# A change to a kernel

A Trainium2 kernel in Tile for eight cores. Each change is traced through the code before it is run; then its result is given, and at the end why.

## The reference

~~~python
import numpy as np
import jax
import jax.numpy as jnp
def _softmax(x, axis=-1):
    return jax.nn.softmax(x, axis=axis)
def _gelu(x):
    return jax.nn.gelu(x, approximate=True)
def _silu(x):
    return jax.nn.silu(x)
def _sigmoid(x):
    return jax.nn.sigmoid(x)
def _layernorm(x, axis=-1, eps=1e-05):
    m = jnp.mean(x, axis=axis, keepdims=True)
    v = jnp.var(x, axis=axis, keepdims=True)
    return (x - m) / jnp.sqrt(v + eps)
def _scatter_add(tgt, idx, src, axis=0):
    return tgt.at[idx].add(src)
def _segment_sum(src, seg, n):
    return jax.ops.segment_sum(src, seg, n)
kernel_name = 'mk_macaron_d1_jaxref_r2_fcdcc5'
def setup_float32(seed: int=0):
    np.random.seed(seed)
    _w = jnp.asarray
    def _L0_attn_setup():
        import jax, jax.numpy as jnp
        import numpy as np
        import math
        B, T, D, H = (2, 1024, 512, 16)
        DH = D // H
        def _rope_tensor(t, dh):
            pos = jnp.arange(t, dtype=jnp.float32)
            angles = pos[:, None] / 10000.0 ** (jnp.arange(0, dh, 2, dtype=jnp.float32) / dh)
            rope = jnp.stack([jnp.cos(angles), jnp.sin(angles)], axis=-1).reshape(t, dh)
            return rope
        def _rotate(x):
            return jnp.stack([-x[..., 1::2], x[..., 0::2]], axis=-1).reshape(x.shape)
        key = jax.random.key(0)
        k1, k2, k3 = jax.random.split(key, 3)
        x = jax.random.normal(k1, (B, T, D), dtype=jnp.float32)
        Wqkv = jax.random.normal(k2, (3 * D, D), dtype=jnp.float32) * 0.02
        bqkv = jnp.zeros((3 * D,), dtype=jnp.float32)
        Wproj = jax.random.normal(k3, (D, D), dtype=jnp.float32) * 0.02
        bproj = jnp.zeros((D,), dtype=jnp.float32)
        return {'x': x, 'Wqkv': Wqkv, 'bqkv': bqkv, 'Wproj': Wproj, 'bproj': bproj}
    _L0_attn_in = _L0_attn_setup()
    def _L0_ffn_setup():
        import jax, jax.numpy as jnp
        import numpy as np
        D_MODEL = 512
        M = 64
        INNER = 16
        key = jax.random.key(0)
        ks = jax.random.split(key, 9)
        def init(k, shape, fan_in):
            bound = 1.0 / np.sqrt(fan_in)
            return jax.random.uniform(k, shape, jnp.float32, -bound, bound)
        x = jax.random.normal(ks[0], (16, 2048, D_MODEL), dtype=jnp.float32)
        Win = init(ks[1], (D_MODEL, M), D_MODEL)
        bin_ = init(ks[2], (M,), D_MODEL)
        W1 = init(ks[3], (M, INNER), 1)
        b1 = init(ks[4], (M, INNER), 1)
        W2 = init(ks[5], (M, INNER), INNER)
        b2 = init(ks[6], (M,), INNER)
        Wout = init(ks[7], (M, D_MODEL), M)
        bout = init(ks[8], (D_MODEL,), M)
        return {'x': x, 'Win': Win, 'bin_': bin_, 'W1': W1, 'b1': b1, 'W2': W2, 'b2': b2, 'Wout': Wout, 'bout': bout}
    _L0_ffn_in = _L0_ffn_setup()
    _d = {'L0_attn_x': _L0_attn_in['x'], 'L0_attn_Wqkv': _L0_attn_in['Wqkv'], 'L0_attn_bqkv': _L0_attn_in['bqkv'], 'L0_attn_Wproj': _L0_attn_in['Wproj'], 'L0_attn_bproj': _L0_attn_in['bproj'], 'L0_ffn_Win': _L0_ffn_in['Win'], 'L0_ffn_bin_': _L0_ffn_in['bin_'], 'L0_ffn_W1': _L0_ffn_in['W1'], 'L0_ffn_b1': _L0_ffn_in['b1'], 'L0_ffn_W2': _L0_ffn_in['W2'], 'L0_ffn_b2': _L0_ffn_in['b2'], 'L0_ffn_Wout': _L0_ffn_in['Wout'], 'L0_ffn_bout': _L0_ffn_in['bout']}
    _x0 = _d['L0_attn_x']
    _d['L0_attn_x'] = jax.random.normal(jax.random.fold_in(jax.random.key(0), 1), (4, 2048, 512), dtype=_x0.dtype)
    del _x0
    return _d
def reference_float32(L0_attn_x, L0_attn_Wqkv, L0_attn_bqkv, L0_attn_Wproj, L0_attn_bproj, L0_ffn_Win, L0_ffn_bin_, L0_ffn_W1, L0_ffn_b1, L0_ffn_W2, L0_ffn_b2, L0_ffn_Wout, L0_ffn_bout):
    def _L0_attn_ref(x, Wqkv, bqkv, Wproj, bproj):
        import jax, jax.numpy as jnp
        import numpy as np
        import math
        B, T, D, H = (2, 1024, 512, 16)
        DH = D // H
        def _rope_tensor(t, dh):
            pos = jnp.arange(t, dtype=jnp.float32)
            angles = pos[:, None] / 10000.0 ** (jnp.arange(0, dh, 2, dtype=jnp.float32) / dh)
            rope = jnp.stack([jnp.cos(angles), jnp.sin(angles)], axis=-1).reshape(t, dh)
            return rope
        def _rotate(x):
            return jnp.stack([-x[..., 1::2], x[..., 0::2]], axis=-1).reshape(x.shape)
        b, t, d = x.shape
        qkv = x @ Wqkv.T + bqkv
        qkv = qkv.reshape(b, t, H, 3 * DH).transpose(0, 2, 1, 3)
        q, k, v = jnp.split(qkv, 3, axis=-1)
        rope = _rope_tensor(t, DH)
        q = q * rope + _rotate(q) * (1.0 - rope)
        k = k * rope + _rotate(k) * (1.0 - rope)
        att = jnp.einsum('bhtd,bhsd->bhts', q, k) * (1.0 / math.sqrt(DH))
        causal = jnp.tril(jnp.ones((t, t), dtype=bool))
        att = jnp.where(causal, att, -jnp.inf)
        att = jax.nn.softmax(att, axis=-1)
        y = jnp.einsum('bhts,bhsd->bhtd', att, v)
        y = y.transpose(0, 2, 1, 3).reshape(b, t, d)
        return y @ Wproj.T + bproj
    def _L0_ffn_ref(x, Win, bin_, W1, b1, W2, b2, Wout, bout):
        import jax, jax.numpy as jnp
        import numpy as np
        D_MODEL = 512
        M = 64
        INNER = 16
        s = jnp.einsum('btd,dm->btm', x, Win) + bin_
        h = jax.nn.relu(s[..., None] * W1 + b1)
        g = jnp.einsum('btmh,mh->btm', h, W2) + b2
        out = jnp.einsum('btm,md->btd', g, Wout) + bout
        return out
    x = L0_attn_x
    x = x + 0.5 * _L0_ffn_ref(_layernorm(x, axis=-1), L0_ffn_Win, L0_ffn_bin_, L0_ffn_W1, L0_ffn_b1, L0_ffn_W2, L0_ffn_b2, L0_ffn_Wout, L0_ffn_bout)
    x = x + _L0_attn_ref(_layernorm(x, axis=-1), L0_attn_Wqkv, L0_attn_bqkv, L0_attn_Wproj, L0_attn_bproj)
    x = x + 0.5 * _L0_ffn_ref(_layernorm(x, axis=-1), L0_ffn_Win, L0_ffn_bin_, L0_ffn_W1, L0_ffn_b1, L0_ffn_W2, L0_ffn_b2, L0_ffn_Wout, L0_ffn_bout)
    return x
_drawn_inputs = setup_float32
def setup_float32(seed=0):
    import zlib
    import numpy as np
    out = dict(_drawn_inputs(seed))
    spreads = {'L0_attn_bqkv': (0.0, 0.1), 'L0_attn_bproj': (0.0, 0.1)}
    factors = {'L0_ffn_bin_': 8.0}
    for name, (base, spread) in spreads.items():
        noise = np.random.default_rng([zlib.crc32(name.encode()), seed]).standard_normal(out[name].shape)
        drawn = base * np.exp(spread * noise) if base else spread * noise
        out[name] = jnp.asarray(drawn.astype(out[name].dtype))
    for name, factor in factors.items():
        out[name] = (out[name] * factor).astype(out[name].dtype)
    return out
def setup_inputs():
    return {k: jnp.asarray(v).astype(jnp.bfloat16) for k, v in setup_float32(0).items()}
def reference(**inputs):
    out = reference_float32(**{k: v.astype(jnp.float32) for k, v in inputs.items()})
    return jax.tree.map(lambda v: v.astype(jnp.bfloat16), out)
~~~

## The kernel

This version passes the check below. Parts that the changes do not touch are left out, as marked.

~~~python
import ml_dtypes
import numpy as np
from concourse import mybir
from concourse.libnrt import (
    TRN2_NUM_CORES_PER_NODE,
    PhysicalAddress,
    get_dma_mask_from_physical,
    logical_to_physical_core_id,
)
F32 = mybir.dt.float32
BF16 = mybir.dt.bfloat16
ACT = mybir.ActivationFunctionType
OP = mybir.AluOpType
POOL = mybir.EngineType.Pool
D = 512
H = 16
DH = 32
NG = 4
NQ = 4
CW = 256
LT = 1024
VW = 33
S_BUFS = 3
W_BUFS = 1
def input_shard_spec():
    return {"L0_attn_x": (("core_a", "core_b"), None, None)}
def _tables():
    d = np.arange(DH)
    c = np.arange(LT)
    rope = np.zeros((2, 128, 2, LT), np.float32)
    mask = np.zeros((2, 128, 2, 64), np.float32)
    i = np.arange(64)
    for r in range(2):
        t = 128 * (c // 64) + 64 * r + c % 64
        ang = t[None, :] / 10000.0 ** ((d - d % 2)[:, None] / DH)
        tab = np.where((d % 2)[:, None] == 0, np.cos(ang), np.sin(ang))
        rope[r, :, 0] = np.tile(tab, (4, 1))
# ... lines 38 to 45 stand in the diff
        rot[k, k + 1] = 1.0
    ones = np.zeros((128, 128), np.float32)
    ones[0] = 1.0
    const = np.stack([np.eye(128, dtype=np.float32), rot, ones], 1)
    return (x.astype(ml_dtypes.bfloat16) for x in (rope, mask, const))
def kernel(tc, ins, outs):
    nc = tc.nc
    ins = {k: v[tuple(slice(None) for _ in v.shape)] for k, v in ins.items()}
    x_in = ins["L0_attn_x"]
    out = outs[0][:, :, :]
    rope_np, mask_np, const_np = _tables()
    rope_d = nc.inline_tensor(rope_np, name="rope_tab")
    mask_d = nc.inline_tensor(mask_np, name="mask_tab")
    const_d = nc.inline_tensor(const_np, name="const_tab")
    nc.scalar.preload_act_table_set("natural_log_exp_and_others")
    from contextlib import ExitStack
    with ExitStack() as es:
        cp = es.enter_context(tc.sbuf_pool(name="cp", bufs=1))
# ... lines 64 to 72 stand in the diff
        recv = [
            nc.dram_tensor(f"recv{q}", [4, 512, D], BF16)[:, :, :] for q in range(NQ)
        ]
        shared = [t[:] for t in (*krecv, *vE, *vO)] + recv
        cc = es.enter_context(
            tc.collective(
                replica_groups=[list(range(8))], shared_outs=shared, sems=2 * NQ
            )
# ... lines 81 to 157 stand in the diff
            pattern=[[-1, 64], [0, 16]],
            compare_op=OP.is_equal,
            fill=0.0,
# ... lines 161 to 170 stand in the diff
        nc.gpsimd.affine_select(
            gw[:, :, 0:64],
            w2c[:].unsqueeze(2).broadcast_to([128, 8, 64]),
            pattern=[[128, 8], [-16, 64]],
            compare_op=OP.is_ge,
            fill=0.0,
            base=0,
            channel_multiplier=1,
        )
        nc.gpsimd.affine_select(
            gw[:, :, 0:64],
            gw[:, :, 0:64],
            pattern=[[-128, 8], [16, 64]],
            compare_op=OP.is_ge,
            fill=0.0,
            base=15,
            channel_multiplier=-1,
# ... lines 188 to 201 stand in the diff
                nc.vector.tensor_copy(dst, src)
        pb = bank()
        for k in range(2):
            nc.tensor.matmul(
                pb[:, k : k + 1], lhsT=brow[:, 1536 + 128 * k : 1664 + 128 * k],
                rhs=onesrow[0:1, 0:1], start=True, stop=True, skip_group_check=True,
            )
        bias_f = cp.tile([128, 2], F32, name="bias_f")
        nc.vector.tensor_copy(bias_f[:], pb[:, 0:2])
        bias_s, bias_g = bias_f[:, 0:1], bias_f[:, 1:2]
        bqk = cp.tile([128, 2, NG], F32, name="bqk")
# ... lines 213 to 219 stand in the diff
                    pb[:, k : k + 1], lhsT=brow[:, 128 * k : 128 * k + 128],
# ... lines 221 to 232 stand in the diff
                    for e in range(3):
                        nc.tensor.transpose(
                            p[:, 128 * e : 128 * e + 128],
                            wq_sb[:, 3 * g + e, 128 * kd : 128 * kd + 128],
                            ident,
                        )
                    evac(
                        wt[:, :, kd, 128 * g : 128 * g + 128].rearrange(
                            "p c (h d) -> p h c d", h=4
# ... lines 242 to 247 stand in the diff
                for k in range(4):
                    nc.tensor.transpose(
                        p[:, 128 * k : 128 * k + 128],
                        wpr_sb[:, k, 128 * kd : 128 * kd + 128],
                        ident,
                    )
                evac(wpt[:, kd, :], p[:, 0:512])
                yield
        def layernorm_t(src, xT):
            st = wp.tile([128, 2, 6], F32, name="st")
            mv = wp.tile([128, 2, 2], F32, name="mv")
            rs = wp.tile([128, 2], F32, name="rs")
# ... lines 260 to 266 stand in the diff
            for j in range(2):
                nc.vector.tensor_scalar(
                    xh[:, j], src[:, j], mv[:, j, 0:1], rs[:, j : j + 1],
                    op0=OP.subtract, op1=OP.mult,
                )
            yield
            for j in range(2):
                p = bank(BF16)
                for kd in range(4):
                    nc.tensor.transpose(
                        p[:, 128 * kd : 128 * kd + 128],
                        xh[:, j, 128 * kd : 128 * kd + 128],
                        ident,
                    )
                evac(
                    xT[:, :, 128 * j : 128 * j + 128],
                    p[:, 0:512].rearrange("p (k c) -> p k c", k=4),
                )
                yield
        def ffn(xT, res, dst):
            p = bank()
            for kd in range(4):
                nc.tensor.matmul(
                    p[:, 0:CW], lhsT=win[:, kd, :], rhs=xT[:, kd, :],
                    start=kd == 0, stop=kd == 3,
                )
            sT = wp.tile([128, CW], BF16, name="sT")
# ... lines 294 to 310 stand in the diff
                yield
            p = bank()
            for k in range(8):
                nc.tensor.matmul(
# ... lines 315 to 333 stand in the diff
        vown = [cp.tile([128, 2, H, VW], BF16, name=f"vown{q}") for q in range(NQ)]
        kall = [cp.tile([128, NG, 4, 128], BF16, name=f"kall{q}") for q in range(NQ)]
        for q in range(NQ):
# ... lines 337 to 402 stand in the diff
            kdst = krecv[q][:].rearrange("p g c -> p (g c)")
            vsrc = vown[q][:].rearrange("p j h e -> p (j h e)")
            for arm in tc.SwitchCoreId([POOL], n=NODE):
                peer = int(arm) ^ 1
                pa = PhysicalAddress.from_phys(peer)
                m = get_dma_mask_from_physical(int(arm), peer)
                for dst, src in (
                    (kdst, ksrc),
                    (vE[q][64:128].rearrange("p j e -> p (j e)"), vsrc[0:64]),
                    (vO[q][0:64].rearrange("p j e -> p (j e)"), vsrc[64:128]),
                ):
                    cc.remote_dma(
                        dst, src, remote_sem=cc.sems[q], pid=pa.pnc, routing_id=pa.rid,
                        dma_engine_mask=m,
                    )
            nc.sync.dma_start(
                out=vE[q][0:64].rearrange("p j e -> p (j e)"), in_=vsrc[0:64]
            )
            nc.sync.dma_start(
                out=vO[q][64:128].rearrange("p j e -> p (j e)"), in_=vsrc[64:128]
            )
        def kcopy(q, own):
            for a in range(2):
                dst = kall[q][:].rearrange("p g (j a) s -> p g j a s", a=2)[:, :, :, a]
                src = kT[q] if own else krecv[q]
                src = src[:].rearrange("p g (j a i) -> p g j a i", j=2, a=2)[:, :, :, a]
                lo = 64 * (a if own else 1 - a)
                nc.vector.tensor_copy(dst[:, :, :, lo : lo + 64], src)
        def arrive(q):
            cc.wait_inc(
                cc.sems[q], 48, acquire=[krecv[q][:], vE[q][:], vO[q][:]]
            )
            kcopy(q, False)
        SC = DH ** -0.5
        pidx = [0]
        def units(q):
            res = []
            for i in range(2 * q):
                res.append([(2 * i, 0, 256, 0), (2 * i + 1, 0, 256, 256)])
            m = 4 * q
            res.append([(m + 1, 64, 192, 0), (m, 0, 256, 192)])
            res.append([(m + 3, 192, 64, 0), (m + 2, 128, 128, 64)])
            return res
        ysb = {}
        rden = {}
        def vblock(m, h):
            t = vE if m % 2 == 0 else vO
            return t[m // 4][:, (m % 4) // 2, VW * h : VW * h + VW]
        def scores(q, g, u):
# ... lines 452 to 458 stand in the diff
                        tiles[h // 2][:, h % 2, off : off + w],
                        lhsT=kall[m // 4][32 * h : 32 * h + 32, g, m % 4, :],
                        rhs=qT[q][32 * h : 32 * h + 32, g, c0 : c0 + w],
                        start=True, stop=True,
                    )
            for pr in range(2):
                nc.scalar.activation(
# ... lines 466 to 485 stand in the diff
            for vi, v in enumerate(us):
                for si, (m, c0, w, off) in enumerate(v):
                    for tt in range(2):
                        if c0 < 128 * tt + 128:
                            n_last[tt] = (vi, si)
            for si, (m, c0, w, off) in enumerate(u):
                for tt in range(2):
                    lo = 128 * tt - c0
                    if lo + 128 <= 0:
                        continue
                    for h in range(4):
                        if lo >= 0:
                            st = pt[:, h, 64 + off + lo : 64 + off + lo + 128]
                        else:
                            st = pt[:, h, 0:128]
                        nc.tensor.matmul(
                            acc[:, tt, h, :], lhsT=st, rhs=vblock(m, 4 * g + h),
                            start=tt not in first, stop=n_last[tt] == (ui, si),
                            skip_group_check=True,
                        )
                    first.add(tt)
            if ui == len(us) - 1:
                rd = rden[q][:, g]
                nc.vector.reciprocal(rd, acc[:, :, :, 32:33])
                nc.vector.tensor_tensor(
                    ysb[q][:].rearrange("p t (h d) -> p t h d", h=H)[
                        :, :, 4 * g : 4 * g + 4, :
                    ],
                    acc[:, :, :, 0:32], rd.broadcast_to([128, 2, 4, 32]), op=OP.mult,
                )
        def post(q):
            y = ysb[q]
            yT = wp.tile([128, 4, CW], BF16, name="yT")
            for j in range(2):
                p = bank(BF16)
                for kd in range(4):
                    nc.tensor.transpose(
                        p[:, 128 * kd : 128 * kd + 128],
                        y[:, j, 128 * kd : 128 * kd + 128], ident,
                    )
                nc.vector.tensor_copy(
                    yT[:, :, 128 * j : 128 * j + 128],
                    p[:, 0:512].rearrange("p (k c) -> p k c", k=4),
# ... lines 529 to 548 stand in the diff
            yield from ffn(xT, x2, o)
            gather(q, o)
        ov = out.rearrange("b (q j a w i) d -> b w q a i j d", q=NQ, j=2, a=2, w=2, i=64)
        def gather(q, o):
            sem = cc.sems[NQ + q]
            for arm in tc.SwitchCoreId([POOL], n=4 * NODE):
                me = int(arm) % NODE
                first = arm.logical - arm.logical % 8
                rank = arm.logical % 8
                peer = logical_to_physical_core_id(first, arm.node_id_4, trn_type="TRN2") % NODE
                if rank:
                    pa = PhysicalAddress.from_phys(peer)
                    dst = recv[q][rank // 2].rearrange(
                        "(j a w i) d -> w a i j d", j=2, a=2, w=2
                    )[rank % 2]
                    for a in range(2):
                        cc.remote_dma(
                            dst[a], o[64 * a : 64 * a + 64], remote_sem=sem, pid=pa.pnc,
                            routing_id=pa.rid, dma_engine_mask=masks8(me, peer),
# ... lines 568 to 570 left out
            with tc.If(pid == 0):
                part = recv[q][0].rearrange("(j a w i) d -> w a i j d", j=2, a=2, w=2)[1]
                for a in range(2):
                    pa_ = slice(64 * a, 64 * a + 64)
# ... lines 575 to 588 left out
        for q in range(NQ):
            ysb[q] = cp.tile([128, 2, D], BF16, name=f"ysb{q}")
            rden[q] = cp.tile([128, NG, 2, 4, 1], F32, name=f"rden{q}")
        x1T = {}
        def prework_a(q):
            xT = wp.tile([128, 4, CW], BF16, name="xT")
            yield from layernorm_t(xt[q], xT)
            yield from ffn(xT, xt[q], x1[q])
            x1T[q] = wp.tile([128, 4, CW], BF16, name="x1T")
            yield from layernorm_t(x1[q], x1T[q])
        def prework_k(q):
            yield from qk(q, x1T[q], 1, kT[q])
            yield from vproj(q, x1T[q])
            kcopy(q, True)
            send(q)
        def prework_q(q):
            yield from qk(q, x1T[q], 0, qT[q])
            arrive(q)
        def drain(gen):
            for _ in gen:
                pass
        def prework(q):
# ... lines 611 to 627 stand in the diff
            nc.gpsimd.memset(t[:, :, 0:64], 0.0)
        steps = []
        for q in range(NQ):
            us = units(q)
            for g in range(NG):
                for ui in range(len(us)):
                    steps.append((q, g, ui, us))
        jobs = {
            0: [prework(2)],
            1: [],
            2: [prework(3), post(0)],
            3: [post(1), post(2)],
        }
        need = {2: [], 3: []}
        queue = []
        def slot():
            while queue:
                try:
                    next(queue[0])
# ... lines 647 to 672 stand in the diff
    return bass.ds(start, size)
~~~

## The check

Each version is built for the chip and then run in the instruction-level simulator with its race detector on. The run must end, and the outputs must be finite and agree with the reference within bounds. A version can fail by a data race, a semaphore race, a deadlock, NaN or inf, wrong values, a read of memory that it has not written, or a refusal by the build. The simulator fills memory that was never written with NaN and refuses most reads of bytes that still belong to an earlier tile. Tile gives a tile its slot at its first write; tiles of one tag take their slots in the order in which the code first writes them, while other ready work may be reordered; a deadlock over slots is found when the kernel is built. The race detector takes semaphore waits and drains, with what follows from them, as order. Queue order serves between TensorE's matmuls and transposes, except in the row-tile case below; on another engine it does not order a compute instruction's write after an earlier compute instruction's read, whatever the distance. It also counts as data races, when nothing orders them, two engines on one PSUM bank and 32-partition quadrant, reads included; two matmuls from different row tiles of one tiling mode into one bank and quadrant; and two Pool instructions in which different Q7 cores both read or both write the same 16 partitions, the cores being counted from each operand's start partition. A wait on an engine's compute instruction covers its earlier compute instructions. Most reads of SBUF or PSUM bytes last written under another tensor's name are refused, padding included.

## Change 1, to the kernel above

~~~diff
--- before.py
+++ after.py
@@ -38,8 +38,8 @@
         rope[r, :, 1] = np.tile(1.0 - tab, (4, 1))
         own = (i[:, None] <= i[None, :]).astype(np.float32)
         other = np.full((64, 64), float(r))
-        mask[r, 0:64, 0], mask[r, 64:128, 0] = own, other
-        mask[r, 0:64, 1], mask[r, 64:128, 1] = other, own
+        mask[r, 0:64, 0], mask[r, 64:128, 0] = other, own
+        mask[r, 0:64, 1], mask[r, 64:128, 1] = own, other
     rot = np.zeros((128, 128), np.float32)
     for k in range(0, 128, 2):
         rot[k + 1, k] = -1.0
@@ -64,9 +64,7 @@
         wp = es.enter_context(tc.sbuf_pool(name="wp", bufs=2))
         early_stack = ExitStack()
         ep = early_stack.enter_context(tc.sbuf_pool(name="ep", bufs=1))
-        ps_s = es.enter_context(tc.psum_pool(name="ps_s", bufs=S_BUFS))
-        ps_a = es.enter_context(tc.psum_pool(name="ps_a", bufs=1))
-        ps_w = es.enter_context(tc.psum_pool(name="ps_w", bufs=W_BUFS))
+        ps_e = early_stack.enter_context(tc.psum_pool(name="ps_e", bufs=8))
         krecv = [cp.tile([128, NG, CW], BF16, name=f"krecv{q}") for q in range(NQ)]
         vE = [cp.tile([128, 2, H * VW], BF16, name=f"vE{q}") for q in range(NQ)]
         vO = [cp.tile([128, 2, H * VW], BF16, name=f"vO{q}") for q in range(NQ)]
@@ -81,77 +79,82 @@
         )
         pid = nc.sync.partition_id()
         r = pid % 2
+        ENG = mybir.EngineType
+        es.enter_context(
+            tc.manual_schedule(
+                engines={ENG.PE, ENG.Activation, ENG.DVE, ENG.Pool, ENG.SP}
+            )
+        )
         const = cp.tile([128, 3, 128], BF16, name="const")
         ident, rotp, onesrow = const[:, 0, :], const[:, 1, :], const[:, 2, :]
-        xv = x_in[0].rearrange("(q j a w i) d -> w a i q j d", q=NQ, j=2, a=2, w=2, i=64)
+        xv = x_in[0].rearrange("(n a w i) d -> w a i n d", n=2 * NQ, a=2, w=2, i=64)
         xall = cp.tile([128, NQ, 2, D], BF16, name="xall")
         xt = [xall[:, q] for q in range(NQ)]
-        for qs in (slice(0, 1), slice(1, NQ)):
+        win = cp.tile([128, 4, 128], BF16, name="win")
+        w1 = cp.tile([64, 16], BF16, name="w1")
+        w2r = cp.tile([8, 128], BF16, name="w2r")
+        brow = ep.tile([1, 1792], BF16, name="brow")
+        exw = cp.tile([128, 8 * 128], BF16, name="exw")
+        gw = cp.tile([128, 8, 128], BF16, name="gw")
+        wout = cp.tile([128, D], BF16, name="wout")
+        bprow = cp.tile([128, D], BF16, name="bprow")
+        wq_sb = ep.tile([128, 12, D], BF16, name="wq_sb")
+        wpr_sb = ep.tile([128, 4, D], BF16, name="wpr_sb")
+        rope = cp.tile([128, 2, LT], BF16, name="rope")
+        mask = cp.tile([128, 2, 64], BF16, name="mask")
+        eps = cp.tile([128, 1], F32, name="eps")
+        def load_x(lo, hi):
             for a in range(2):
-                for q in range(NQ)[qs]:
-                    nc.sync.dma_start(
-                        out=xall[64 * a : 64 * a + 64, q],
-                        in_=xv[bass_ds(r, 1), a, :, q].rearrange("w i j d -> (w i) j d"),
-                    )
-            if qs.start == 0:
-                nc.scalar.dma_start(out=const[:], in_=const_d[:, :, :])
-                win = cp.tile([128, 4, 128], BF16, name="win")
-                nc.gpsimd.memset(win[:, :, 64:128], 0.0)
-                nc.scalar.dma_start(
-                    out=win[:, :, 0:64],
-                    in_=ins["L0_ffn_Win"].rearrange("(k p) m -> p k m", p=128),
-                )
-                w1 = cp.tile([64, 16], BF16, name="w1")
-                nc.scalar.dma_start(out=w1[:], in_=ins["L0_ffn_W1"])
-                w2r = cp.tile([8, 128], BF16, name="w2r")
-                nc.scalar.dma_start(
-                    out=w2r[:],
-                    in_=ins["L0_ffn_W2"].flatten().rearrange("(k p) -> k p", p=128),
-                )
-                brow = ep.tile([1, 1792], BF16, name="brow")
-                nc.vector.memset(brow[:, 1536:1792], 0.0)
-                nc.vector.memset(brow[:, 1600:1601], 1.0)
-                nc.vector.memset(brow[:, 1728:1729], 1.0)
-                nc.sync.dma_start(out=brow[:, 1536:1600], in_=ins["L0_ffn_bin_"].unsqueeze(0))
-                nc.sync.dma_start(out=brow[:, 1664:1728], in_=ins["L0_ffn_b2"].unsqueeze(0))
-                exw = cp.tile([128, 8 * 128], BF16, name="exw")
-                nc.gpsimd.memset(exw[:], 0.0)
-                gw = cp.tile([128, 8, 128], BF16, name="gw")
-                nc.gpsimd.memset(gw[:], 0.0)
-                wout = cp.tile([128, D], BF16, name="wout")
-                nc.gpsimd.memset(wout[:], 0.0)
-                nc.sync.dma_start(out=wout[0:64, :], in_=ins["L0_ffn_Wout"])
                 nc.sync.dma_start(
-                    out=wout[64:65, :], in_=ins["L0_ffn_bout"].unsqueeze(0)
-                )
-                wq_sb = ep.tile([128, 12, D], BF16, name="wq_sb")
-                wqv = ins["L0_attn_Wqkv"].rearrange("(k p) d -> p k d", p=128)
-                for k in range(0, 12, 6):
-                    nc.scalar.dma_start(out=wq_sb[:, k : k + 6], in_=wqv[:, k : k + 6])
-                nc.scalar.dma_start(
-                    out=brow[:, 0:1536].rearrange("o (c n d) -> o c n d", c=3, d=DH),
-                    in_=ins["L0_attn_bqkv"]
-                    .rearrange("(n c d) -> c n d", c=3, d=DH)
-                    .unsqueeze(0),
-                )
-        rope = cp.tile([128, 2, LT], BF16, name="rope")
+                    out=xall[64 * a : 64 * a + 64].rearrange("p q j d -> p (q j) d")[
+                        :, 2 * lo : 2 * hi
+                    ],
+                    in_=xv[bass_ds(r, 1), a, :, 2 * lo : 2 * hi].rearrange(
+                        "w i n d -> (w i) n d"
+                    ),
+                )
+        nc.vector.memset(brow[:, 1536:1792], 0.0)
+        nc.vector.memset(brow[:, 1600:1601], 1.0)
+        nc.vector.memset(brow[:, 1728:1729], 1.0)
+        nc.vector.memset(wout[:], 0.0)
+        nc.vector.memset(exw[:], 0.0)
+        nc.vector.memset(gw[:], 0.0)
+        nc.vector.memset(win[:, :, 64:128], 0.0)
+        nc.vector.memset(eps[:], 1e-5)
+        nc.vector.memset(bprow[:], 0.0)
+        nc.scalar.dma_start(out=const[:], in_=const_d[:, :, :])
+        nc.scalar.dma_start(
+            out=win[:, :, 0:64],
+            in_=ins["L0_ffn_Win"].rearrange("(k p) m -> p k m", p=128),
+        )
+        load_x(0, 1)
+        nc.gpsimd.dma_start(out=w1[:], in_=ins["L0_ffn_W1"])
+        nc.gpsimd.dma_start(
+            out=w2r[:], in_=ins["L0_ffn_W2"].flatten().rearrange("(k p) -> k p", p=128)
+        )
+        nc.gpsimd.dma_start(out=brow[:, 1536:1600], in_=ins["L0_ffn_bin_"].unsqueeze(0))
+        nc.gpsimd.dma_start(out=brow[:, 1664:1728], in_=ins["L0_ffn_b2"].unsqueeze(0))
+        nc.gpsimd.dma_start(out=wout[0:64, :], in_=ins["L0_ffn_Wout"])
+        nc.gpsimd.dma_start(out=wout[64:65, :], in_=ins["L0_ffn_bout"].unsqueeze(0))
+        wqv = ins["L0_attn_Wqkv"].rearrange("(k p) d -> p k d", p=128)
+        nc.sync.dma_start(out=wq_sb[:, 0:6], in_=wqv[:, 0:6])
+        load_x(1, 2)
+        nc.sync.dma_start(out=wq_sb[:, 6:12], in_=wqv[:, 6:12])
         nc.sync.dma_start(
             out=rope[:], in_=rope_d[bass_ds(r, 1)].rearrange("w p k c -> (w p) k c")
         )
-        mask = cp.tile([128, 2, 64], BF16, name="mask")
+        nc.sync.dma_start(
+            out=brow[:, 0:1536].rearrange("o (c n d) -> o c n d", c=3, d=DH),
+            in_=ins["L0_attn_bqkv"].rearrange("(n c d) -> c n d", c=3, d=DH).unsqueeze(0),
+        )
+        load_x(2, NQ)
         nc.sync.dma_start(
             out=mask[:], in_=mask_d[bass_ds(r, 1)].rearrange("w p k c -> (w p) k c")
         )
-        wpr_sb = ep.tile([128, 4, D], BF16, name="wpr_sb")
-        nc.scalar.dma_start(
+        nc.sync.dma_start(
             out=wpr_sb[:], in_=ins["L0_attn_Wproj"].rearrange("(k p) d -> p k d", p=128)
         )
-        bprow = cp.tile([128, D], BF16, name="bprow")
-        nc.gpsimd.memset(bprow[:], 0.0)
-        nc.scalar.dma_start(out=bprow[0:1, :], in_=ins["L0_attn_bproj"].unsqueeze(0))
-        eps = cp.tile([128, 1], F32, name="eps")
-        nc.vector.memset(eps[:], 1e-5)
-        nc.vector.tensor_scalar(wout[:], wout[:], 0.5, None, op0=OP.mult)
+        nc.sync.dma_start(out=bprow[0:1, :], in_=ins["L0_attn_bproj"].unsqueeze(0))
         nc.gpsimd.affine_select(
             exw[0:64, :].rearrange("p (m i) -> p m i", i=16),
             w1[:].unsqueeze(1).broadcast_to([64, 64, 16]),
@@ -161,10 +164,11 @@
             base=0,
             channel_multiplier=1,
         )
-        nc.sync.dma_start(
+        nc.gpsimd.dma_start(
             out=exw[64:65, :], in_=ins["L0_ffn_b1"].flatten().unsqueeze(0)
         )
-        w2p = ps_w.tile([128, 8], BF16, name="wk")
+        nc.vector.tensor_scalar(wout[:], wout[:], 0.5, None, op0=OP.mult)
+        w2p = ps_e.tile([128, 8], BF16, name="wk")
         nc.tensor.transpose(w2p[:], w2r[:], ident[0:8, 0:8])
         w2c = cp.tile([128, 8], BF16, name="w2c")
         nc.vector.tensor_copy(w2c[:], w2p[:])
@@ -188,14 +192,19 @@
         )
         early = [True]
         flip = [0]
+        late = {}
+        def width():
+            return 512 if early[0] else 256
         def bank(dt=F32):
-            n = 512 if dt == F32 else 1024
             if early[0]:
-                t = ps_s.tile([128, 2 * n], dt, name="sc")
-                return t[:, 0:n]
-            return ps_w.tile([128, n], dt, name="wk")[:]
+                n = 512 if dt == F32 else 1024
+                return ps_e.tile([128, n], dt, name="wk")[:]
+            flip[0] += 1
+            p = late["w"][:, 256 * (flip[0] % 2) : 256 * (flip[0] % 2) + 256]
+            return p if dt == F32 else p.bitcast(dt)
         def evac(dst, src):
-            flip[0] += 1
+            if early[0]:
+                flip[0] += 1
             if early[0] and flip[0] % 2:
                 nc.scalar.copy(dst, src)
             else:
@@ -213,7 +222,7 @@
         bv = cp.tile([128, H, DH], BF16, name="bv")
         wt = cp.tile([128, 3, 4, D], BF16, name="wt")
         wpt = cp.tile([128, 4, D], BF16, name="wpt")
-        def transpose_weights():
+        def biases():
             pb = bank()
             for k in range(8):
                 nc.tensor.matmul(
@@ -221,12 +230,15 @@
                     rhs=onesrow[0:1, 0:1], start=True, stop=True, skip_group_check=True,
                 )
             nc.vector.tensor_copy(bqk[:].rearrange("p c g -> p (c g)"), pb[:, 0:8])
+            yield
             pb = bank()
             nc.tensor.matmul(
                 pb[:, 0:512], lhsT=onesrow[0:1, :], rhs=brow[:, 1024:1536],
                 start=True, stop=True,
             )
-            nc.vector.tensor_copy(bv[:].rearrange("p h d -> p (h d)"), pb[:, 0:512])
+            nc.scalar.copy(bv[:].rearrange("p h d -> p (h d)"), pb[:, 0:512])
+            yield
+        def transpose_weights():
             for g in range(NG):
                 for kd in range(4):
                     p = bank(BF16)
@@ -242,6 +254,7 @@
                         ),
                         p[:, 0:384].rearrange("p (h c d) -> p h c d", h=4, c=3),
                     )
+                    yield
         def transpose_wproj():
             for kd in range(4):
                 p = bank(BF16)
@@ -260,7 +273,7 @@
             for j in range(2):
                 nc.vector.bn_stats(st[:, j], src[:, j])
                 nc.vector.bn_aggr(mv[:, j], st[:, j])
-            yield
+                yield
             nc.scalar.activation(rs[:], mv[:, :, 1], ACT.Ln, bias=eps[:])
             nc.scalar.activation(rs[:], rs[:], ACT.Exp, scale=-0.5)
             xh = wp.tile([128, 2, D], BF16, name="xh")
@@ -294,17 +307,18 @@
             nc.vector.tensor_scalar(sT[:], p[:, 0:CW], bias_s, None, op0=OP.add)
             yield
             hT = wp.tile([128, 8, CW], BF16, name="hT")
-            for k in range(4):
+            n = width() // CW
+            for k in range(0, 8, n):
                 p = bank()
-                for e in range(2):
+                for e in range(n):
                     nc.tensor.matmul(
                         p[:, CW * e : CW * e + CW],
-                        lhsT=exw[:, 128 * (2 * k + e) : 128 * (2 * k + e) + 128],
+                        lhsT=exw[:, 128 * (k + e) : 128 * (k + e) + 128],
                         rhs=sT[:], start=True, stop=True,
                     )
-                dsth = hT[:, 2 * k : 2 * k + 2, :]
-                srch = p[:, 0:512].rearrange("p (e c) -> p e c", e=2)
-                if early[0] and k % 2:
+                dsth = hT[:, k : k + n, :]
+                srch = p[:, 0 : n * CW].rearrange("p (e c) -> p e c", e=n)
+                if early[0] and k % 4:
                     nc.scalar.activation(dsth, srch, ACT.Relu)
                 else:
                     nc.vector.tensor_scalar(dsth, srch, 0.0, None, op0=OP.max)
@@ -315,19 +329,23 @@
                     p[:, 0:CW], lhsT=gw[:, k, :], rhs=hT[:, k, :],
                     start=k == 0, stop=k == 7,
                 )
-                if k == 3:
+                if k == 3 and not early[0]:
                     yield
             gT = wp.tile([128, CW], BF16, name="gT")
             nc.vector.tensor_scalar(gT[:], p[:, 0:CW], bias_g, None, op0=OP.add)
             yield
+            n = width()
             for j in range(2):
-                p = bank()
-                nc.tensor.matmul(
-                    p[:, 0:D], lhsT=gT[:, 128 * j : 128 * j + 128], rhs=wout[:],
-                    start=True, stop=True,
-                )
-                nc.vector.tensor_tensor(dst[:, j], p[:, 0:D], res[:, j], op=OP.add)
-                yield
+                for c in range(0, D, n):
+                    p = bank()
+                    nc.tensor.matmul(
+                        p[:, 0:n], lhsT=gT[:, 128 * j : 128 * j + 128],
+                        rhs=wout[:, c : c + n], start=True, stop=True,
+                    )
+                    nc.vector.tensor_tensor(
+                        dst[:, j, c : c + n], p[:, 0:n], res[:, j, c : c + n], op=OP.add
+                    )
+                    yield
         x1 = [cp.tile([128, 2, D], F32, name=f"x1_{q}") for q in range(NQ)]
         qT = [cp.tile([128, NG, CW], BF16, name=f"qT{q}") for q in range(NQ)]
         kT = [cp.tile([128, NG, CW], BF16, name=f"kT{q}") for q in range(NQ)]
@@ -337,66 +355,65 @@
             nc.gpsimd.memset(vown[q][:, :, :, 32:33], 1.0)
         def qk(q, xT, c, dstT):
             cs = slice(CW * q, CW * q + CW)
-            for gp in range(2):
+            n = width() // CW
+            for g0 in range(0, NG, n):
+                raw = wp.tile([128, 2, CW], BF16, name="raw")
                 p = bank()
-                raw = wp.tile([128, 2, CW], BF16, name="raw")
-                for e in range(2):
-                    g = 2 * gp + e
+                for e in range(n):
+                    g = g0 + e
+                    pe = p[:, CW * e : CW * e + CW]
                     for kd in range(4):
                         nc.tensor.matmul(
-                            p[:, CW * e : CW * e + CW],
-                            lhsT=wt[:, c, kd, 128 * g : 128 * g + 128],
-                            rhs=xT[:, kd, :],
-                            start=kd == 0, stop=kd == 3,
+                            pe, lhsT=wt[:, c, kd, 128 * g : 128 * g + 128],
+                            rhs=xT[:, kd, :], start=kd == 0, stop=kd == 3,
                         )
                     if early[0]:
                         nc.scalar.activation(
-                            raw[:, e], p[:, CW * e : CW * e + CW], ACT.Identity,
-                            bias=bqk[:, c, g : g + 1],
+                            raw[:, e], pe, ACT.Identity, bias=bqk[:, c, g : g + 1]
                         )
                     else:
                         nc.vector.tensor_scalar(
-                            raw[:, e], p[:, CW * e : CW * e + CW],
-                            bqk[:, c, g : g + 1], None, op0=OP.add,
+                            raw[:, e], pe, bqk[:, c, g : g + 1], None, op0=OP.add
                         )
-                    yield
+                yield
                 t1 = wp.tile([128, 2, CW], BF16, name="t1")
                 nc.gpsimd.tensor_tensor(
-                    t1[:], raw[:],
-                    rope[:, 0, cs].unsqueeze(1).broadcast_to([128, 2, CW]),
+                    t1[:, 0:n], raw[:, 0:n],
+                    rope[:, 0, cs].unsqueeze(1).broadcast_to([128, n, CW]),
                     op=OP.mult,
                 )
                 pr = bank()
                 nc.tensor.matmul(
-                    pr[:, 0:512], lhsT=rotp,
-                    rhs=raw[:].rearrange("p e c -> p (e c)"), start=True, stop=True,
+                    pr[:, 0 : n * CW], lhsT=rotp,
+                    rhs=raw[:, 0:n].rearrange("p e c -> p (e c)"), start=True, stop=True,
                 )
                 t2 = wp.tile([128, 2, CW], BF16, name="t2")
                 nc.vector.tensor_tensor(
-                    t2[:], pr[:, 0:512].rearrange("p (e c) -> p e c", e=2),
-                    rope[:, 1, cs].unsqueeze(1).broadcast_to([128, 2, CW]),
+                    t2[:, 0:n], pr[:, 0 : n * CW].rearrange("p (e c) -> p e c", e=n),
+                    rope[:, 1, cs].unsqueeze(1).broadcast_to([128, n, CW]),
                     op=OP.mult,
                 )
                 yield
                 nc.vector.tensor_tensor(
-                    dstT[:, 2 * gp : 2 * gp + 2, :], t1[:], t2[:], op=OP.add
+                    dstT[:, g0 : g0 + n, :], t1[:, 0:n], t2[:, 0:n], op=OP.add
                 )
         def vproj(q, xT):
+            n = width()
             for j in range(2):
-                p = bank()
-                for kd in range(4):
-                    nc.tensor.matmul(
-                        p[:, 0:D], lhsT=xT[:, kd, 128 * j : 128 * j + 128],
-                        rhs=wt[:, 2, kd, :], start=kd == 0, stop=kd == 3,
-                    )
-                    if kd == 1:
-                        yield
-                nc.vector.tensor_tensor(
-                    vown[q][:, j, :, 0:32],
-                    p[:, 0:D].rearrange("p (h d) -> p h d", h=H),
-                    bv[:], op=OP.add,
-                )
-                yield
+                for c in range(0, D, n):
+                    p = bank()
+                    for kd in range(4):
+                        nc.tensor.matmul(
+                            p[:, 0:n], lhsT=xT[:, kd, 128 * j : 128 * j + 128],
+                            rhs=wt[:, 2, kd, c : c + n], start=kd == 0, stop=kd == 3,
+                        )
+                    h0, h1 = c // DH, (c + n) // DH
+                    nc.vector.tensor_tensor(
+                        vown[q][:, j, h0:h1, 0:32],
+                        p[:, 0:n].rearrange("p (h d) -> p h d", d=DH),
+                        bv[:, h0:h1], op=OP.add,
+                    )
+                    yield
         NODE = TRN2_NUM_CORES_PER_NODE
         def send(q):
             ksrc = kT[q][:].rearrange("p g c -> p (g c)")
@@ -452,7 +469,7 @@
             width = sum(s[2] for s in u)
             pt = ptile[pidx[0] % NP]
             pidx[0] += 1
-            tiles = [ps_s.tile([128, 2, 512], F32, name="sc") for _ in range(2)]
+            tiles = [late["s"].tile([128, 2, 512], F32, name="sc") for _ in range(2)]
             for m, c0, w, off in u:
                 for h in range(4):
                     nc.tensor.matmul(
@@ -466,20 +483,20 @@
                     pt[:, 2 * pr : 2 * pr + 2, 64 : 64 + width],
                     tiles[pr][:, :, 0:width], ACT.Exp, scale=SC,
                 )
-            for m, c0, w, off in u:
-                if m >= 4 * q:
-                    dia = pt[:, :, 64 + off : 128 + off]
-                    nc.gpsimd.tensor_tensor(
-                        dia, dia,
-                        mask[:, m % 2, :].unsqueeze(1).broadcast_to([128, 4, 64]),
-                        op=OP.mult,
-                    )
+            if u[0][0] >= 4 * q:
+                b = u[1][3]
+                dia = pt[:, :, 64 : 64 + 2 * b].rearrange("p h (b c) -> p h b c", b=2)
+                dia = dia[:, :, :, 0:64]
+                nc.gpsimd.tensor_tensor(
+                    dia, dia, mask[:].unsqueeze(1).broadcast_to([128, 4, 2, 64]),
+                    op=OP.mult,
+                )
             return pt
         accs = {}
         def values(q, g, ui, us, pt):
             u = us[ui]
             if ui == 0:
-                accs[0] = ps_a.tile([128, 2, 4, VW], F32, name="acc")
+                accs[0] = late["a"].tile([128, 2, 4, VW], F32, name="acc")
                 accs[1] = set()
             acc, first = accs[0], accs[1]
             n_last = {}
@@ -529,20 +546,23 @@
                 )
                 yield
             x2 = wp.tile([128, 2, D], F32, name="x2")
+            n = width()
             for j in range(2):
-                p = bank()
-                for kd in range(4):
+                for c in range(0, D, n):
+                    p = bank()
+                    for kd in range(4):
+                        nc.tensor.matmul(
+                            p[:, 0:n], lhsT=yT[:, kd, 128 * j : 128 * j + 128],
+                            rhs=wpt[:, kd, c : c + n], start=kd == 0, stop=False,
+                        )
                     nc.tensor.matmul(
-                        p[:, 0:D], lhsT=yT[:, kd, 128 * j : 128 * j + 128],
-                        rhs=wpt[:, kd, :], start=kd == 0, stop=False,
-                    )
-                    if kd == 1:
-                        yield
-                nc.tensor.matmul(
-                    p[:, 0:D], lhsT=onesrow, rhs=bprow[:], start=False, stop=True
-                )
-                nc.vector.tensor_tensor(x2[:, j], p[:, 0:D], x1[q][:, j], op=OP.add)
-                yield
+                        p[:, 0:n], lhsT=onesrow, rhs=bprow[:, c : c + n],
+                        start=False, stop=True,
+                    )
+                    nc.vector.tensor_tensor(
+                        x2[:, j, c : c + n], p[:, 0:n], x1[q][:, j, c : c + n], op=OP.add
+                    )
+                    yield
             xT = wp.tile([128, 4, CW], BF16, name="xT")
             yield from layernorm_t(x2, xT)
             o = wp.tile([128, 2, D], BF16, name="o")
@@ -611,17 +631,36 @@
             yield from prework_a(q)
             yield from prework_k(q)
             yield from prework_q(q)
-        drain(prework_a(0))
-        transpose_weights()
-        drain(prework_k(0))
-        drain(prework_a(1))
-        drain(prework_k(1))
-        drain(prework_q(0))
-        drain(transpose_wproj())
+        def chain(*gens):
+            for gen in gens:
+                yield from gen
+        def together(*gens):
+            gens = list(gens)
+            while gens:
+                for gen in list(gens):
+                    try:
+                        next(gen)
+                    except StopIteration:
+                        gens.remove(gen)
+        c1 = prework_a(1)
+        wts = transpose_weights()
+        c0 = prework_a(0)
+        for k, _ in enumerate(c0):
+            next(wts, None)
+            if k >= 6:
+                next(c1, None)
+        drain(wts)
+        drain(biases())
+        together(prework_k(0), c1)
+        together(prework_k(1), prework_q(0), transpose_wproj())
         drain(prework_q(1))
         early[0] = False
         early_stack.close()
         lp = es.enter_context(tc.sbuf_pool(name="lp", bufs=1))
+        late["s"] = es.enter_context(tc.psum_pool(name="ps_s", bufs=S_BUFS))
+        late["a"] = es.enter_context(tc.psum_pool(name="ps_a", bufs=1))
+        late["p"] = es.enter_context(tc.psum_pool(name="ps_w", bufs=W_BUFS))
+        late["w"] = late["p"].tile([128, 512], F32, name="wk")
         NP = 5
         ptile = [lp.tile([128, 4, 576], BF16, name=f"pt{k}") for k in range(NP)]
         for t in ptile:
@@ -647,26 +686,23 @@
                     return
                 except StopIteration:
                     queue.pop(0)
-        ENG = mybir.EngineType
-        order = {ENG.PE, ENG.Activation, ENG.DVE, ENG.Pool}
         LAG = 2
-        with tc.manual_schedule(engines=order):
-            pts = []
-            for n, (q, g, ui, us) in enumerate(steps):
-                if g == 0 and ui == 0:
-                    while queue and q >= 2:
-                        slot()
-                if g == 0 and ui == min(3, len(us) - 1):
-                    queue.extend(jobs[q])
-                pts.append(scores(q, g, us[ui]))
-                slot()
-                if n >= LAG:
-                    values(*steps[n - LAG], pts[n - LAG])
-                slot()
-            for n in range(len(steps) - LAG, len(steps)):
-                values(*steps[n], pts[n])
-            while queue:
-                slot()
+        pts = []
+        for n, (q, g, ui, us) in enumerate(steps):
+            if g == 0 and ui == 0:
+                while queue and q >= 2:
+                    slot()
+            if g == 0 and ui == min(3, len(us) - 1):
+                queue.extend(jobs[q])
+            pts.append(scores(q, g, us[ui]))
+            slot()
+            if n >= LAG:
+                values(*steps[n - LAG], pts[n - LAG])
+            slot()
+        for n in range(len(steps) - LAG, len(steps)):
+            values(*steps[n], pts[n])
+        while queue:
+            slot()
         drain(post(NQ - 1))
 def bass_ds(start, size):
     import concourse.bass as bass
~~~

### Trace

**Step 1. Hunks in order.**
- `_tables`: the two mask planes swap contents.
- Pools: `ps_s`, `ps_a`, `ps_w` move later. `ps_e` (8 PSUM slots, tag `wk`) lives in `early_stack`.
- `tc.manual_schedule` now spans nearly everything and includes SP.
- Loads: `xall` goes through `load_x` with a merged `n`; memsets move to VectorE; several DMAs move to Pool or SP.
- `w2p` moves to `ps_e`.
- `bank()`: early gives a `ps_e` tile; late gives alternate 256-column halves of the one tile `late["w"]`, bitcast for BF16.
- `biases` is split out; the weight transposes yield.
- `ffn`, `qk`, `vproj`, `post`: piece size follows `width()`, 512 early and 256 late.
- `scores`: one mask multiply per diagonal unit.
- The driver interleaves generators; late PSUM pools open after `early_stack.close()`.

**Step 2. Mask.** Do the planes match the blocks? The old code used `mask[:, m % 2]`: plane 0 had own keys on 0:64, plane 1 on 64:128. A diagonal unit is `[(m + 1, 64, 192, 0), (m, 0, 256, 192)]`, so the odd block stands first. New plane 0 has `other` on 0:64 and `own` on 64:128, which is the odd mask. For the first unit `b = 192`: `pt[:, :, 64:448]` splits into two runs of 192, and their first 64 columns start at 64 and 256, that is offsets 0 and 192. For the second unit `b = 64`: starts 64 and 128, offsets 0 and 64. Both match. An off-diagonal unit has `u[0][0] = 2i < 4q` and is skipped. The operand has three free dims, [4, 2, 64], like the `ysb` multiply; all of it is in SBUF, legal for Pool, and each core stays on its own partitions.

**Step 3. Loads.** `(n a w i)` with n = 8 gives 8·2·2·64 = 2048 rows, and n = 2q + j reproduces `(q j)`. `load_x(0,1)`, `(1,2)` and `(2,4)` cover n 0:2, 2:4 and 4:8, so every `xt[q]` is written. `r` comes from `nc.sync.partition_id()`, and `load_x`, rope and mask all issue on `nc.sync`.

Does every memset precede the DMA on the same bytes? `wout[:]`, `exw[:]`, `brow[:, 1536:1792]` and `bprow[:]` are memset above their DMAs in code. The halving of `wout` stands after both `wout` DMAs. The `exw[64:65]` DMA touches another partition than the select on `exw[0:64]`. No DMA casts, so the queues are legal.

**Step 4. PSUM space.** Early: 8 slots of one bank each (512 F32 or 1024 BF16 = 2 KiB). Late: `sc` 3 × 2 banks, `acc` 2·4·33·4 = 1056 bytes in one bank, `wk` one bank, 8 in all. They open after `ps_e` closes, and the last early generator, `drain(prework_q(1))`, stands above the close.

**Step 5. One late bank shared by two halves.** Could TensorE write one half while VectorE reads the other? That would be a collision under the Trainium skill's PSUM page, which asks for guarding by bank and quadrant. Both halves are slices of one Tile tile, and Tile's tracker serializes two engines on one bank within a tensor. Late reads are all by VectorE: `evac` takes `tensor_copy`, and `qk` and `ffn` take their VectorE branches.

Can one half's start flag clear the bits of a group open in the other? The PSUM page says `first_mm` clears the whole bank's bits and leaves data. The one late group that spans a yield is in `ffn`, at `if k == 3 and not early[0]`. `slot()` advances only `queue[0]` and pops it only at StopIteration, so no other `bank()` call falls between matmuls 3 and 4; `scores` and `values` use other banks. In `post` and `vproj` the mid-group yields are gone. No two groups are open together.

**Step 6. The bitcast.** 256 F32 columns become 512 BF16; the transposes fill 4·128 = 512 and `p[:, 0:512]` reads just those. Output dtype equals input dtype, and the runs are even and word aligned. No byte is read unwritten. Whether the access pattern's `bitcast` widens the last dim is builder behaviour not printed; the name suggests it.

**Step 7. Piece loops late.** In `ffn`, n = 1: k = 0..7 writes `hT[:, k:k+1]` from `p[:, 0:256]`; early, n = 2 with k = 0, 2, 4, 6. All eight are filled either way. The output has c = 0 and 256. `vproj` has heads 0:8, then 8:16. `qk` has g0 = 0..3 late, and writes and reads only `raw[:, 0:1]`, `t1[:, 0:1]`, `t2[:, 0:1]`. `width` inside `scores` is local to it and calls nothing.

**Step 8. Slots under fixed order.** Could code order ask for a third live tile of a two-slot tag? In `c0` with `c1` each generator holds at most one `st`, `mv`, `rs`, `xh`, `sT`, `hT` or `gT`, so two live. `xT`: one each. `x1T[2]` needs `x1T[0]`, whose last reader is `prework_q(0)`, early; `x1T[3]` needs `x1T[1]`, read last in `prework_q(1)`, also early.

In `together(prework_k(1), prework_q(0), transpose_wproj())`, first trip: two `raw` tiles. Second: `t1` and the `rotp` matmul read them. Third: each adds, then asks for its second `raw`, whose old holder is already read in code. Early `bank` tiles are written and evacuated within one advance. Code order is therefore a legal order.

**Step 9. Cross-core waits.** `send(0)` ends `prework_k(0)`, in the `together` before the one holding `arrive(0)`; `send(1)` precedes `arrive(1)` in `prework_q(1)`; `prework(2)` and `prework(3)` send before they arrive. `arrive` still waits for 48, for three remote copies of 16. Every core follows the same order, so no wait precedes the peer's matching send. `post(0)` is queued behind `prework(3)`, so all sends are issued before the first `gather`; root blocking SP there holds up no peer's keys. The rest of `gather` is left out and unchanged.

**Step 10. Producers before readers.** `wt` is finished by `drain(wts)`, and `bqk` and `bv` by `drain(biases())`, before `prework_k(0)`. `wpt` ends in the second `together`, before any `post`. `ptile` zeros at 0:64 are still written before `scores`. `late["s"]` and `late["a"]` are set before the step loop.

**Step 11. Weighing.** No place ended in a fault. The riskiest new access is the shared late bank; one tile object, `late["p"].tile([128, 512], F32, name="wk")`, together with the one-generator `slot()`, closes it. What is left is builder doubt: the bitcast, closing pools inside the manual order, and SP within it around `tc.If`. The forecast is that the version passes.

Verdict before the run: it passes the check (chance of passing: 77 in 100).

### Result

The version passed the check.

## Why change 1 passed

A near version gave wrong values:

~~~text
AssertionError: relative error 1.982619e-01 > 2e-2
assert 0.19826188512063952 < 0.02
~~~

From that version to this one:

~~~diff
--- before.py
+++ after.py
@@ -168,4 +168,5 @@
             out=exw[64:65, :], in_=ins["L0_ffn_b1"].flatten().unsqueeze(0)
         )
+        nc.vector.tensor_scalar(wout[:], wout[:], 0.5, None, op0=OP.mult)
         w2p = ps_e.tile([128, 8], BF16, name="wk")
         nc.tensor.transpose(w2p[:], w2r[:], ident[0:8, 0:8])
~~~

The break that the near version shows is the loss of the factor 0.5 that the reference puts on both feed-forward terms. In the printed code it exists only as `nc.vector.tensor_scalar(wout[:], wout[:], 0.5, None, op0=OP.mult)`. `ffn` multiplies `gT` by `wout` and adds the product straight to `res` with `op=OP.add`, and no printed line after that supplies it.

The change deletes that line from below the `eps` memset and adds it again below the `exw[64:65, :]` DMA. The two versions differ by this line alone. Without it both feed-forward terms come out doubled: finite, with the reported relative error 0.198 against 2e-2.

Place matters as well as presence. The line stands after the memset and after both Pool-queue DMAs into `wout[0:64, :]` and `wout[64:65, :]`. It reads and rewrites the whole tile, so Tile's dependency tracking makes it wait for both transfers, and `ffn`'s matmuls for it. Row 64 holds `bout`, which meets the 1.0 placed at `brow[:, 1728:1729]`, so the bias is halved too. Scaling ahead of the DMAs would be overwritten (not run).

The deciding rule is arithmetic, from the code and the reference. The near version would be wrong on a chip as well (not run there).

The trace in hindsight. Step 3 decided it: "The halving of `wout` stands after both `wout` DMAs" is true and is what the near version lacked. Step 1 does not list that move, and step 11 calls the shared late bank riskiest; the near run points to the scale instead.

Step 9 is false in "`arrive` still waits for 48": `cc.wait_inc` only declares that count, 3 × 16, and executes nothing by default. This core's later accesses to the `acquire` buffers wait, `kcopy(q, False)` first. Its "root blocking SP there" rests on left-out lines of `gather`.

The pass settles, for the build and the simulator, step 6's `bitcast` and step 11's doubts over closing pools and SP inside the manual order.

To carry over. When a setup block is rewritten and a constant factor is folded into a weight tile, check that the scaling line survives the move, stands after every load of that tile, and covers the bias row as well.
